# A change to a kernel

A Trainium2 kernel in raw Bass. Each change is traced through the code before it is run; then its result is given, and at the end why.

## The inputs

From the reference program:

~~~python
kernel_name = 'mk_adaln_ffn_d2_seqx_r4_e2e80c'
~~~

The reference program's inputs, by name, type and shape:

~~~text
x: float32 [32, 64, 1024]
cond_512: float32 [32, 128]
L0_cond_weights: float32 [4, 64, 64, 3]
L0_cond_biases: float32 [4, 64]
L0_cond_mod_w: float32 [4, 64, 128]
L0_cond_mod_b: float32 [4, 64]
L0_ffn_A: float32 [64, 16, 1024]
L0_ffn_B: float32 [64, 1024, 16]
L0_ffn_Wr: float32 [64, 1024]
L1_cond_weights: float32 [4, 64, 64, 3]
L1_cond_biases: float32 [4, 64]
L1_cond_mod_w: float32 [4, 64, 128]
L1_cond_mod_b: float32 [4, 64]
L1_ffn_qweight: int32 [128, 1024]
L1_ffn_scales: float32 [1024, 1]
L1_ffn_zeros: float32 [1024, 1]
L1_ffn_bias: float32 [1024]
~~~

## The kernel

This version passes the check below. Parts that the changes do not touch are left out, as marked.

~~~python
from contextlib import ExitStack
import numpy as np
import concourse.bass as bass
import concourse.mybir as mybir
F32 = mybir.dt.float32
F32R = mybir.dt.float32r
I32 = mybir.dt.int32
ALU = mybir.AluOpType
ACT = mybir.ActivationFunctionType
AX = mybir.AxisListType
class Buffers:
    pass
B, C, D = 32, 64, 1024
STYLE = 128
P = 128
NPAIR = B // 2
H = D // 2
DOWN_PAIRS, R_PAIRS, E_PAIRS = 3, 4, 4
NE, RANK = 64, 16
KR = NE * RANK
GROUPS = ((0, 384), (384, 768), (768, NE + KR))
ONES, QCOLS = 2, 342
KT = D // P
TAPS = 3
LAYERS = 4
SCALE = 1.0 / float(np.sqrt(C * TAPS ** 2))
# ... lines 27 to 32 left out
def program(nc, t):
    with ExitStack() as outer:
        def sem(name):
            return outer.enter_context(nc.semaphore(name))
        def tensor(stack, name, shape, dt):
            return stack.enter_context(nc.sbuf_tensor(name, shape, dt))
        conv_ps = [outer.enter_context(nc.psum_tensor(f"conv_ps{i}", [P, 512], F32)) for i in range(2)]
        fold_ps = [outer.enter_context(nc.psum_tensor(f"fold_ps{i}", [P, 512], F32)) for i in range(2)]
        prod_ps = [outer.enter_context(nc.psum_tensor(f"prod_ps{i}", [P, 512], F32)) for i in range(2)]
        turn_ps = [outer.enter_context(nc.psum_tensor(f"turn_ps{i}", [P, 512], F32)) for i in range(2)]
# ... lines 43 to 48 left out
        style_tab = tensor(outer, "style_tab", [P, LAYERS, B], F32)
        demod_tab = tensor(outer, "demod_tab", [P, LAYERS, B], F32)
# ... lines 51 to 54 left out
        S = Buffers()
        S.link = sem("link")
        S.edges_clear = sem("edges_clear")
        S.edges_loaded = sem("edges_loaded")
        S.edges_copied = sem("edges_copied")
        S.ident_ready = sem("ident_ready")
        S.eps_ready = sem("eps_ready")
        S.pool_link = sem("pool_link")
        S.style_loaded, S.taps_loaded, S.cols_loaded = sem("style_loaded"), sem("taps_loaded"), sem("cols_loaded")
        S.w1_loaded, S.f3_loaded, S.w2_loaded = sem("w1_loaded"), sem("f3_loaded"), sem("w2_loaded")
        S.down_loaded, S.up_loaded, S.turn_loaded = sem("down_loaded"), sem("up_loaded"), sem("turn_loaded")
        S.down_blurred, S.up_blurred, S.turn_blurred = sem("down_blurred"), sem("up_blurred"), sem("turn_blurred")
        S.hi = {g: sem(f"hi_{g}") for g in ("w1", "f3", "f2", "turn", "w2", "down")}
        S.lo = {g: sem(f"lo_{g}") for g in ("w1", "f3", "f2", "turn", "w2", "down")}
        S.down_ready = sem("down_ready")
        S.scale3_ready = sem("scale3_ready")
        S.a_hi_ready, S.a_lo_ready = sem("a_hi_ready"), sem("a_lo_ready")
        S.style_done = sem("style_done")
        S.style_sq_ready = sem("style_sq_ready")
        S.style_tab_ready = sem("style_tab_ready")
        S.pads_ready = sem("pads_ready")
        S.tiles_cleared = sem("tiles_cleared")
        S.sides_cleared = sem("sides_cleared")
        S.down_wide = sem("down_wide")
        S.three_ready = sem("three_ready")
        S.head_blurred = {g: sem(f"head_blurred_{g}") for g in ("down", "f2", "turn")}
        S.squares_done = sem("squares_done")
        S.tables_ready = sem("tables_ready")
        S.inner_done = sem("inner_done")
        S.inner_ready = sem("inner_ready")
        S.root_ready = sem("root_ready")
        S.bias4_ready = sem("bias4_ready")
        S.edge_ready = sem("edge_ready")
        S.edge_done = sem("edge_done")
        S.edges_done = sem("edges_done")
        S.fold3_done = sem("fold3_done")
        S.fold_in_hi = sem("fold_in_hi")
        S.fold_in_ready = sem("fold_in_ready")
        S.fold3_ready = sem("fold3_ready")
        S.fold2_done = sem("fold2_done")
        S.fold3_hi = sem("fold3_hi")
        S.fold2_ready = sem("fold2_ready")
        S.fold2_lo = sem("fold2_lo")
        S.cond_done = sem("cond_done")
        S.cond_out = sem("cond_out")
        S.fold2_hi = sem("fold2_hi")
        S.xin_loaded0 = sem("xin_loaded0")
        S.xin_loaded1 = sem("xin_loaded1")
        S.layer1_done = sem("layer1_done")
        S.xin_hi = sem("xin_hi")
        S.xin_split = sem("xin_split")
        S.cond_ready = sem("cond_ready")
        S.layer1_scaled = sem("layer1_scaled")
        S.layer1_hi = sem("layer1_hi")
        S.layer1_ready = sem("layer1_ready")
        S.turned = sem("turned")
        S.xt_hi = sem("xt_hi")
        S.xt_ready = sem("xt_ready")
        S.x1_ready = sem("x1_ready")
        S.hidden_done = sem("hidden_done")
        S.gated = sem("gated")
        S.gated_turned = sem("gated_turned")
        S.hgt_ready = sem("hgt_ready")
        S.out_done = sem("out_done")
        S.top_max = sem("top_max")
        S.exp_ready = sem("exp_ready")
        S.hgt_hi = sem("hgt_hi")
        S.tail = sem("tail")
        S.res_loaded = sem("res_loaded")
        S.slot_loaded = [sem(f"slot_loaded{k}") for k in range(SLOTS)]
        S.rowsum_read = sem("rowsum_read")
        S.zeros_added = sem("zeros_added")
        S.biased = sem("biased")
        S.y_ready = sem("y_ready")
        S.x1_stored = sem("x1_stored")
        S.quant_loaded = sem("quant_loaded")
        S.consts_loaded = sem("consts_loaded")
        S.ident_clear = sem("ident_clear")
        S.ones_ready = sem("ones_ready")
        S.y_stored = sem("y_stored")
        S.last_stored = sem("last_stored")
        S.quant_ready = sem("quant_ready")
        S.nibble_ready = sem("nibble_ready")
        S.b_hi_ready = sem("b_hi_ready")
        S.b_lo_ready = sem("b_lo_ready")
        S.a_loaded = [sem(f"a_loaded{k}") for k in range(KT)]
        S.b_loaded = [sem(f"b_loaded{k}") for k in range(KT)]
        x_pairs, out_pairs = t["x"], t["out"]
        def low(out, whole, hi):
            return nc.vector.tensor_tensor(out, whole, hi.bitcast(F32), ALU.subtract)
        link_count = [0]
        def link(v, ins):
            link_count[0] += 1
            ins.then_inc(S.link, 1)
            v.wait_ge(S.link, link_count[0])
        def products(out, stationary, hi, lo, moving_hi, moving_lo):
            n = len(stationary)
            for i, w in enumerate(stationary):
                nc.tensor.matmul(out, hi(w), moving_hi(i), start=(i == 0), stop=False)
                nc.tensor.matmul(out, hi(w), moving_lo(i), start=False, stop=False)
                last = nc.tensor.matmul(out, lo(w), moving_hi(i), start=False, stop=(i == n - 1))
            return last
        def tiles(w):
            return lambda q: w[:, q, :]
        def windows(w):
            return lambda q: w[:, q * C:q * C + P]
# ... lines 161 to 175 stand in the diff
            T = lambda n, s: tensor(stack, f"L{L}_{n}", s, F32)
            s.down_three = T("down_three", [P, 4, C])
            s.down_raw, s.down_sum = T("down_raw", [P, 4, C]), T("down_sum", [P, 2, C])
        def setup_up(stack, L, s):
            T = lambda n, s: tensor(stack, f"L{L}_{n}", s, F32)
            s.up_sum, s.up = T("up_sum", [P, 2, C]), T("up", [P, 6, C])
            s.style_sq = T("style_sq", [P, LAYERS, B])
            s.var, s.root, s.newton = T("var", [P, LAYERS * B]), T("root", [P, LAYERS * B]), T("newton", [P, LAYERS * B])
        def setup_turn(stack, L, s):
            T = lambda n, s: tensor(stack, f"L{L}_{n}", s, F32)
            if not L:
                s.three = T("three", [P, P])
            s.turn_raw, s.turn_out, s.turn_in = T("turn_raw", [P, 11, C]), T("turn_out", [P, 8, C]), T("turn_in", [P, 8, C])
        def setup_edges(stack, L, s):
            T = lambda n, s, d=F32: tensor(stack, f"L{L}_{n}", s, d)
            s.w2_raw, s.turn = T("w2_raw", [P, 2 * P]), T("turn", [P, 8, C])
            s.x_edge = T("x_edge", [P, 2, B, 4])
            if not L:
                s.edge = [T("side0", [P, 2, 4, B]), T("side1", [P, 2, 3, B]), T("side2", [P, 2, 4, B])]
                s.scaled, s.turned = T("side_scaled", [P, 2, 3, B]), T("side_turned", [P, 2, 2, 2, B])
                return
            s.w2_hi, s.w2_lo = T("w2_hi", [P, 2, P], F32R), T("w2_lo", [P, 2, P], F32R)
            s.turn_hi, s.turn_lo = T("turn_hi", [P, 4, P], F32R), T("turn_lo", [P, 4, P], F32R)
            s.down_hi, s.down_lo = T("down_hi", [P, 5 * C], F32R), T("down_lo", [P, 5 * C], F32R)
            s.edge, s.edge_hi, s.edge_lo = [None] * 4, [None] * 4, [None] * 4
            for i in range(2):
                n = 4 - i
                s.edge[i], s.edge_hi[i], s.edge_lo[i] = T(f"side{i}", [P, 2, n, B]), T(f"side_hi{i}", [P, 2, n, B], F32R), T(f"side_lo{i}", [P, 2, n, B], F32R)
                s.edge[i + 2], s.edge_hi[i + 2], s.edge_lo[i + 2] = s.edge[i], s.edge_hi[i], s.edge_lo[i]
            s.scaled = T("side_scaled", [P, 2, 3, B])
        mod_b = lambda s, l: s.cols[:, l:l + 1]
        bias_of = lambda s, l: s.cols[:, LAYERS + l:LAYERS + l + 1]
        def first_loads(sp, L, s):
            sp.dma_start(s.head[:, :], t[f"L{L}_head"]).then_inc(S.style_loaded, 16)
            sp.dma_start(s.taps[:, :, :, :], t[f"L{L}_taps"]).then_inc(S.taps_loaded, 16)
            sp.dma_start(s.w1_raw[:, :], t[f"L{L}_w1"]).then_inc(S.w1_loaded, 16)
        def edge_weight_loads(sp, L, s):
            sp.dma_start(s.turn_raw[:, 3:8, :], t[f"L{L}_turn"]).then_inc(S.turn_loaded, 16)
            sp.dma_start(s.w2_raw[:, :], t[f"L{L}_w2"]).then_inc(S.w2_loaded, 16)
        def edge_loads(sp, s, samples):
            src = x_scratch.rearrange("p (two c) (f j) -> c (p two) f j", two=2, f=2)[:, samples, :, :]
            with nc.allow_non_contiguous_dma(reason="a few words of each row"):
                sp.dma_start(s.x_edge[0:C, 0, samples, 0:4], src[:, :, 0, 0:4]).then_inc(S.edges_loaded, 16)
                sp.dma_start(s.x_edge[C:P, 0, samples, 1:4], src[:, :, 1, 0:3]).then_inc(S.edges_loaded, 16)
                sp.dma_start(s.x_edge[0:C, 1, samples, 0:3], src[:, :, 0, H - 3:H]).then_inc(S.edges_loaded, 16)
                sp.dma_start(s.x_edge[C:P, 1, samples, 0:4], src[:, :, 1, H - 4:H]).then_inc(S.edges_loaded, 16)
        EDGES_LOADED = (16, 16 + 4 * 16)
        def edge_copies(v, s, bufs):
            v.wait_ge(S.x1_ready, 2 * NPAIR + 1)
            v.wait_ge(S.edges_clear, 1)
            for two in range(2):
                n = B - 2 + two
                rows = bufs.res[two * C:(two + 1) * C, :].rearrange("c (f j) -> c f j", f=2)
                nc.vector.tensor_copy(s.x_edge[0:C, 0, n, 0:4], rows[:, 0, 0:4])
                nc.vector.tensor_copy(s.x_edge[C:P, 0, n, 1:4], rows[:, 1, 0:3])
                nc.vector.tensor_copy(s.x_edge[0:C, 1, n, 0:3], rows[:, 0, H - 3:H])
                last = nc.vector.tensor_copy(s.x_edge[C:P, 1, n, 0:4], rows[:, 1, H - 4:H])
            last.then_inc(S.edges_copied, 1)
        tables_ps = (turn_ps[0], fold_ps[0])
        inner_ps = (turn_ps[1], fold_ps[0])
        def style_tensor(pe, L, s):
            pe.wait_ge(S.style_loaded, 16 * (L + 1))
            for l in range(LAYERS):
                last = nc.tensor.matmul(tables_ps[L][:, 64 + l * B:64 + (l + 1) * B], s.mod_wT[:, l, :], s.style_T, start=True, stop=True)
            last.then_inc(S.style_done, 1)
# ... lines 241 to 253 stand in the diff
        def tile_group(s, group):
            if group == "w1":
                return flat2(w1_hi), flat2(w1_lo), s.w1_raw[:, :]
            if group == "f3":
                return flat2(fold3_hi), flat2(fold3_lo), s.f3_raw[:, :]
            if group == "f2":
                return fold2_hi[:, :], fold2_lo[:, :], flat2(s.up)
            if group == "w2":
                return flat2(s.w2_hi), flat2(s.w2_lo), s.w2_raw[:, :]
            if group == "turn":
                return flat2(s.turn_hi), flat2(s.turn_lo), flat2(s.turn)
            return s.down_hi[:, :], s.down_lo[:, :], flat2(s.down)
        def tile_hi(L, s, group):
            hi, _, raw = tile_group(s, group)
            scale = SCALE if group in ("w1", "f3", "w2") else 1.0
            nc.scalar.activation(hi, raw, ACT.Identity, scale=scale).then_inc(S.hi[group], 1)
        def raw_lo(v, L, s, group):
            hi, lo, raw = tile_group(s, group)
            v.wait_ge(S.hi[group], L + 1 if group in FOLD_GROUPS else L)
            nc.vector.scalar_tensor_tensor(out=lo, in0=raw, scalar=SCALE, in1=hi.bitcast(F32), op0=ALU.mult, op1=ALU.subtract).then_inc(S.lo[group], 1)
        def blurred_lo(pool, L, s, group):
            hi, lo, blurred = tile_group(s, group)
            pool.wait_ge(S.hi[group], L + 1 if group in FOLD_GROUPS else L)
            nc.gpsimd.tensor_tensor(lo, blurred, hi.bitcast(F32), ALU.subtract).then_inc(S.lo[group], 1)
        def act_down(act, L, s):
            act.wait_ge(S.down_blurred, L)
            nc.scalar.activation(down_T[:, :, :], s.down[:, 1:4, :], ACT.Identity).then_inc(S.down_ready, 1)
        def act_root(act, L, s):
# ... lines 282 to 284 left out
            nc.scalar.activation(s.root[:, :], tables_ps[L][:, 256:256 + LAYERS * B], ACT.Sqrt, bias=eps_col[:, 0:1],
# ... lines 286 to 310 left out
        def head_turn(act, s):
            act.wait_ge(S.head_blurred["turn"], 1)
            blocks = head_ps["turn"][:, :].rearrange("p (h j c) -> p h j c", h=2, j=4)
            for n, two in enumerate((slice(0, 4, 3), slice(2, 0, -1))):
                last = nc.scalar.activation(s.turn[:, 4 * n:4 * n + 4, :].rearrange("p (h j) c -> p h j c", h=2), blocks[:, ::-1, two, :],
# ... lines 316 to 325 left out
        def head_edge_tensor(pe, s, layer):
            sides = lambda ps, j: ps[:, 0:2 * j * B].rearrange("p (s j) -> p s j", s=2)
            part = lambda k, i, j: s.edge[k][:, :, i:i + j, :].rearrange("p s j b -> p s (j b)")
            def sums(out, stationary, moving):
# ... lines 330 to 334 left out
            if layer in (0, 2):
# ... lines 336 to 338 left out
                last = sums(sides(prod_ps[0], 3), [raw[:, i * P:(i + 1) * P] for i in range(2)], [part(layer, i, 3) for i in range(2)])
            elif layer == 1:
                pe.wait_ge(S.turn_blurred, 1)
                w = s.turn[:, :, :].rearrange("p q c -> p (q c)")
                for m in range(2):
                    last = sums(sides(prod_ps[m], 2), [w[:, (2 * m + i) * P:(2 * m + i + 1) * P] for i in range(2)], [part(1, i, 2) for i in range(2)])
            else:
                pe.wait_ge(S.down_wide, 1)
                w = s.down[:, :, :].rearrange("p q c -> p (q c)")
                for side in range(2):
                    last = sums(prod_ps[1][:, side * B:(side + 1) * B], [w[:, q * C:q * C + P] for q in (2 + side, 1 + side, side)],
                                [s.edge[1][:, side, i, :] for i in range(3)])
            last.then_inc(S.edge_done, 1)
        def head_edge_vector(v, s, step):
            V = nc.vector
            lo_half, hi_half = slice(0, C), slice(C, P)
            def wide(tab, like, rows=slice(0, P)):
                return tab[rows, :].unsqueeze(1).broadcast_to([rows.stop - rows.start, like, B])
            six = lambda ap: ap[:, :, :, :].rearrange("p s j b -> p (s j) b")
            blocks = lambda ps, n: ps[:, 0:n * B].rearrange("p (j b) -> p j b", b=B)
            if step == 0:
                v.wait_ge(S.edges_loaded, 16)
                for side in range(2):
                    last = V.tensor_tensor(s.edge[0][:, side, :, :], s.x_edge[:, side, :, :].rearrange("p b j -> p j b"),
                                           wide(style_tab[:, 0, :], 4), ALU.mult)
                last.then_inc(S.edge_ready, 1)
            if step == 1:
# ... lines 366 to 368 left out
                link(v, V.scalar_tensor_tensor(out=six(s.scaled), in0=blocks(prod_ps[0], 6), scalar=SCALE, in1=wide(scale1, 6), op0=ALU.mult, op1=ALU.mult))
                for side, rows, src, dst in ((0, lo_half, slice(0, 3), slice(0, 3)), (0, hi_half, slice(0, 2), slice(1, 3)),
                                             (1, lo_half, slice(1, 3), slice(0, 2)), (1, hi_half, slice(0, 3), slice(0, 3))):
                    last = V.tensor_tensor(s.edge[1][rows, side, dst, :], s.scaled[rows, side, src, :], wide(bias1, src.stop - src.start, rows), ALU.add)
                last.then_inc(S.edge_ready, 1)
            if step == 2:
# ... lines 375 to 377 left out
                link(v, last)
                for m, side, rows, src, dst in ((0, 0, lo_half, slice(0, 2), slice(0, 3, 2)), (0, 0, hi_half, slice(0, 1), slice(2, 3)),
                                                (0, 1, lo_half, slice(1, 2), slice(1, 2)), (0, 1, hi_half, slice(0, 2), slice(1, 4, 2)),
                                                (1, 0, slice(0, P), slice(0, 2), slice(1, 4, 2)), (1, 1, slice(0, P), slice(0, 2), slice(0, 3, 2))):
                    last = V.tensor_tensor(s.edge[2][rows, side, dst, :], s.turned[rows, m, side, src, :], wide(s.bias2, len(range(4)[src]), rows), ALU.add)
                link(v, last)
                V.tensor_tensor(s.edge[2][lo_half, 0, 0, :], s.edge[2][lo_half, 0, 0, :], s.edge2[lo_half, :], ALU.add)
                V.tensor_tensor(s.edge[2][hi_half, 1, 3, :], s.edge[2][hi_half, 1, 3, :], s.edge2[hi_half, :], ALU.add).then_inc(S.edge_ready, 1)
            if step == 3:
                v.wait_ge(S.edge_done, 3)
                link(v, V.scalar_tensor_tensor(out=six(s.scaled), in0=blocks(prod_ps[0], 6), scalar=SCALE, in1=wide(scale3, 6), op0=ALU.mult, op1=ALU.mult))
                V.tensor_tensor(six(s.edge[1]), six(s.scaled), wide(s.bias3, 6), ALU.add).then_inc(S.edge_ready, 1)
            if step == 4:
                v.wait_ge(S.edge_done, 4)
                link(v, V.tensor_tensor(cond_edge[:, :, :], blocks(prod_ps[1], 2), wide(demod_tab[:, 3, :], 2), ALU.mult))
                V.tensor_scalar(cond_edge[:, :, :], cond_edge[:, :, :], bias_of(s, 3), None, ALU.add).then_inc(S.edges_done, 1)
# ... lines 394 to 409 left out
        def blur_down(pool, L, s):
            G = nc.gpsimd
            pool.wait_ge(S.down_loaded, 16 * (L + 1))
            pool_link(pool, G.tensor_scalar(s.down_three[:, :, :], s.down_raw[:, :, :], 3 * SCALE / 8, None, ALU.mult))
            pool_link(pool, G.tensor_scalar(s.down_raw[:, :, :], s.down_raw[:, :, :], SCALE / 8, None, ALU.mult))
            G.tensor_tensor(s.down[:, 1:4:2, :], s.down_three[:, 0:4:3, :], s.down_raw[:, 1:3, :], ALU.add)
            pool_link(pool, G.tensor_tensor(s.down_sum[:, :, :], s.down_three[:, 1:3, :], s.down_raw[:, 0:4:3, :], ALU.add))
            G.tensor_tensor(s.down[:, 2, :], s.down_sum[:, 0, :], s.down_sum[:, 1, :], ALU.add).then_inc(S.down_blurred, 1)
        def blur_up(pool, L, s):
            G = nc.gpsimd
            pool.wait_ge(S.up_loaded, 16 * (L + 1))
            pool_link(pool, G.tensor_scalar(s.up[:, 1:5, :], s.up[:, 1:5, :], SCALE / 4, None, ALU.mult))
            G.tensor_tensor(s.up_sum[:, 0, :], s.up[:, 3, :], s.up[:, 1, :], ALU.add)
            pool_link(pool, G.tensor_tensor(s.up_sum[:, 1, :], s.up[:, 2, :], s.up[:, 4, :], ALU.add))
            pool_link(pool, G.tensor_scalar(s.up_sum[:, :, :], s.up_sum[:, :, :], 3.0, None, ALU.mult))
            G.tensor_tensor(s.up[:, 2:4, :], s.up_sum[:, :, :], s.up[:, 2:4, :], ALU.add).then_inc(S.up_blurred, 1)
        def blur_turn(pool, L, s):
            G = nc.gpsimd
            pool.wait_ge(S.turn_loaded, 16 * (L + 1))
            pool_link(pool, G.tensor_scalar(s.turn_raw[:, 3:8, :], s.turn_raw[:, 3:8, :], SCALE / 4, None, ALU.mult))
            z = lambda shift: s.turn_raw[:, 3 - shift:11 - shift, :]
            G.tensor_tensor(s.turn_out[:, :, :], z(0), z(3), ALU.add)
            pool_link(pool, G.tensor_tensor(s.turn_in[:, :, :], z(1), z(2), ALU.add))
            pool_link(pool, G.tensor_scalar(s.turn_in[:, :, :], s.turn_in[:, :, :], 3.0, None, ALU.mult))
            for tile, (first, second) in enumerate(TURN_TILES):
                two = slice(first, second + 1, second - first) if second > first else slice(first, second - 1 if second else None, second - first)
                last = G.tensor_tensor(s.turn[:, 2 * tile:2 * tile + 2, :], s.turn_in[:, two, :], s.turn_out[:, two, :], ALU.add)
            last.then_inc(S.turn_blurred, 1)
        def sums_vector(v, L, s):
# ... lines 439 to 453 stand in the diff
            v.wait_ge(S.cols_loaded, 16 * (L + 1))
            for l in range(LAYERS):
                last = V.tensor_scalar(style_tab[:, l, :], tables_ps[L][:, 64 + l * B:64 + (l + 1) * B], mod_b(s, l), None, ALU.add)
            link(v, last)
            v.sem_inc(S.style_tab_ready, 1)
            V.tensor_tensor(s.style_sq[:, :, :], style_tab[:, :, :], style_tab[:, :, :], ALU.mult).then_inc(S.style_sq_ready, 1)
        def tables_vector(v, L, s):
            n = L + 1
            V = nc.vector
            v.wait_ge(S.root_ready, n)
            demod = demod_tab[:, :, :].rearrange("o l b -> o (l b)")
            V.tensor_scalar(s.var[:, :], tables_ps[L][:, 256:256 + LAYERS * B], SCALE * SCALE, EPS, ALU.mult, ALU.add)
            link(v, V.reciprocal(demod, s.root[:, :]))
            link(v, V.tensor_tensor(s.newton[:, :], demod, demod, ALU.mult))
            link(v, V.tensor_tensor(s.newton[:, :], s.newton[:, :], s.var[:, :], ALU.mult))
            link(v, V.tensor_scalar(s.newton[:, :], s.newton[:, :], -0.5, 1.5, ALU.mult, ALU.add))
            link(v, V.tensor_tensor(demod, demod, s.newton[:, :], ALU.mult))
            st, de = (lambda l: style_tab[:, l, :]), (lambda l: demod_tab[:, l, :])
            bi = lambda l: bias_of(s, l)
            V.tensor_tensor(scale3[:, :], de(2), st(3), ALU.mult).then_inc(S.scale3_ready, 1)
            V.tensor_tensor(scale1[:, :], de(0), de(1), ALU.mult)
            V.tensor_scalar(bias1[:, :], de(1), bi(0), None, ALU.mult)
            V.tensor_tensor(scale2[:, :], st(1), st(2), ALU.mult).then_inc(S.tables_ready, 1)
            if L:
                bias_vector(v, L, s)
        def bias_vector(v, L, s):
            V = nc.vector
            st = lambda l: style_tab[:, l, :]
            bi = lambda l: bias_of(s, l)
            V.tensor_scalar(s.bias2[:, :], st(2), bi(1), 2.0, ALU.mult, ALU.mult).then_inc(S.inner_ready, 1)
            V.tensor_scalar(s.edge2[:, :], st(2), bi(1), -0.25, ALU.mult, ALU.mult)
            link(v, V.tensor_scalar(s.bias3[:, :], st(3), bi(2), None, ALU.mult))
        def inner_vector(v, L, s, step):
            V = nc.vector
            v.wait_ge(S.inner_done, 2 * L + step + 1)
            if step == 0:
                link(v, V.tensor_tensor(s.inner[:, :], inner_ps[L][:, 0:B], scale3[:, :], ALU.mult))
                V.scalar_tensor_tensor(out=s.inner[:, :], in0=s.inner[:, :], scalar=SCALE, in1=s.bias3[:, :], op0=ALU.mult, op1=ALU.add).then_inc(S.inner_ready, 1)
            else:
                link(v, V.scalar_tensor_tensor(out=bias4[:, :], in0=inner_ps[L][:, B:2 * B], scalar=SCALE, in1=demod_tab[:, 3, :], op0=ALU.mult, op1=ALU.mult))
                V.tensor_scalar(bias4[:, :], bias4[:, :], bias_of(s, 3), None, ALU.add).then_inc(S.bias4_ready, 1)
# ... lines 495 to 512 left out
        def edge_vector(v, L, s, step):
            V = nc.vector
            lo_half, hi_half = slice(0, C), slice(C, P)
            def wide(tab, like, rows=slice(0, P)):
                return tab[rows, :].unsqueeze(1).broadcast_to([rows.stop - rows.start, like, B])
            def parts(k):
                everything = lambda w: w[k][:, :, :, :].rearrange("p s j b -> p (s j b)")
                link(v, V.tensor_copy(everything(s.edge_hi), everything(s.edge)))
                low(everything(s.edge_lo), everything(s.edge), everything(s.edge_hi)).then_inc(S.edge_ready, 1)
            if step == 0:
# ... lines 523 to 527 left out
                for side in range(2):
                    last = V.tensor_tensor(s.edge[0][:, side, :, :], s.x_edge[:, side, :, :].rearrange("p b j -> p j b"),
                                           wide(style_tab[:, 0, :], 4), ALU.mult)
                link(v, last)
                parts(0)
            if step == 1:
                v.wait_ge(S.edge_done, 4 * L + 1)
                link(v, V.tensor_tensor(s.scaled[:, :, :, :].rearrange("p s j b -> p (s j) b"), prod_ps[0][:, 0:6 * B].rearrange("p (j b) -> p j b", b=B),
                                        wide(scale1, 6), ALU.mult))
                for side, rows, src, dst in ((0, lo_half, slice(0, 3), slice(0, 3)), (0, hi_half, slice(0, 2), slice(1, 3)),
                                             (1, lo_half, slice(1, 3), slice(0, 2)), (1, hi_half, slice(0, 3), slice(0, 3))):
                    last = V.tensor_tensor(s.edge[1][rows, side, dst, :], s.scaled[rows, side, src, :], wide(bias1, src.stop - src.start, rows), ALU.add)
                link(v, last)
                parts(1)
            if step == 2:
                v.wait_ge(S.edge_done, 4 * L + 2)
                link(v, V.memset(s.edge[2][:, :, :, :], 0.0))
                for m in range(2):
# ... lines 546 to 548 left out
                    link(v, last)
                    moves = [((0, lo_half, slice(0, 2), slice(0, 3, 2)), (0, hi_half, slice(0, 1), slice(2, 3)),
                              (1, lo_half, slice(1, 2), slice(1, 2)), (1, hi_half, slice(0, 2), slice(1, 4, 2))),
                             ((0, slice(0, P), slice(0, 2), slice(1, 4, 2)), (1, slice(0, P), slice(0, 2), slice(0, 3, 2)))][m]
                    for side, rows, src, dst in moves:
                        last = V.tensor_tensor(s.edge[2][rows, side, dst, :], s.scaled[rows, side, src, :], wide(s.bias2, src.stop - src.start, rows), ALU.add)
                    link(v, last)
                V.tensor_tensor(s.edge[2][lo_half, 0, 0, :], s.edge[2][lo_half, 0, 0, :], s.edge2[lo_half, :], ALU.add)
                link(v, V.tensor_tensor(s.edge[2][hi_half, 1, 3, :], s.edge[2][hi_half, 1, 3, :], s.edge2[hi_half, :], ALU.add))
                parts(2)
            if step == 3:
                v.wait_ge(S.edge_done, 4 * L + 3)
                six = lambda ap: ap[:, :, :, :].rearrange("p s j b -> p (s j) b")
                link(v, V.tensor_tensor(six(s.scaled), prod_ps[0][:, 0:6 * B].rearrange("p (j b) -> p j b", b=B), wide(scale3, 6), ALU.mult))
                link(v, V.tensor_tensor(six(s.edge[3]), six(s.scaled), wide(s.bias3, 6), ALU.add))
                parts(3)
            if step == 4:
                v.wait_ge(S.edge_done, 4 * L + 4)
                link(v, V.tensor_tensor(cond_edge[:, :, :], prod_ps[1][:, 0:2 * B].rearrange("p (s b) -> p s b", s=2), wide(demod_tab[:, 3, :], 2), ALU.mult))
                V.tensor_scalar(cond_edge[:, :, :], cond_edge[:, :, :], bias_of(s, 3), None, ALU.add).then_inc(S.edges_done, 1)
# ... lines 569 to 571 left out
        def conv_buffers(b):
            T = lambda n, s, d=F32R: tensor(outer, n, s, d)
            b.x_hi, b.x_lo = [T(f"x_hi{a}", [P, H + 1]) for a in range(2)], [T(f"x_lo{a}", [P, H + 1]) for a in range(2)]
            b.h_hi, b.h_lo = [T(f"h_hi{a}", [P, H + 3]) for a in range(2)], [T(f"h_lo{a}", [P, H + 3]) for a in range(2)]
            with ExitStack() as stage:
                setup_down(stage, 1, set1)
            b.v_hi, b.v_lo = T("v_hi", [P, DOWN_PAIRS, 2, C]), T("v_lo", [P, DOWN_PAIRS, 2, C])
            with ExitStack() as stage:
                setup_up(stage, 1, set1)
            b.r_hi, b.r_lo = T("r_hi", [P, R_PAIRS, 2, C]), T("r_lo", [P, R_PAIRS, 2, C])
            b.e_hi, b.e_lo = T("e_hi", [P, E_PAIRS, 2, P]), T("e_lo", [P, E_PAIRS, 2, P])
# ... lines 583 to 665 left out
        def act_split(act, c, a, bufs, first=False):
# ... lines 667 to 672 left out
            nc.scalar.activation(bufs.x_hi[a][:, :], x_in[a][:, :], ACT.Identity, scale=at(style_tab[:, 0, :], c, a, bufs)).then_inc(S.xin_hi, 1)
        def dve_split(v, c, a, bufs, first=False):
# ... lines 675 to 678 left out
            sc = at(style_tab[:, 0, :], c, a, bufs)
# ... lines 680 to 709 left out
        def act_cond(act, c, a, bufs):
            act.wait_ge(S.cond_done, 2 * c + a + 1)
            act.nop(nofuse=True)
            nc.scalar.activation(bufs.cond[:, a, 1:H - 1], conv_ps[a][:, 1:H - 1], ACT.Identity, bias=at(bias4, c, a, bufs),
                                 scale=at(demod_tab[:, LAYERS - 1, :], c, a, bufs)).then_inc(S.cond_out, 1)
# ... lines 715 to 727 left out
        def pe_turn(pe, f, bufs, packed):
            for a in range(2):
                pe.wait_ge(S.cond_ready, 2 * f + a + 1)
                for j in range(4):
                    cols = slice(j, H, 4) if packed else slice(j * P, (j + 1) * P)
                    last = nc.tensor.transpose(turn_ps[a][:, j * P:(j + 1) * P], bufs.cond[:, a, cols], ident[:, :])
# ... lines 734 to 745 left out
        def pe_hidden_hi(pe, f, chunk, end, bufs):
# ... lines 747 to 749 left out
            for k in range(chunk, end):
                pe.wait_ge(S.a_hi_ready, k + 1)
                for n in range(3):
                    cols = slice(*GROUPS[n])
                    for w in (bufs.xt_hi, bufs.xt_lo):
                        nc.tensor.matmul(hidden_ps[n][:, 0:cols.stop - cols.start], w[:, k, :], bufs.a_hi[:, k, cols],
                                         start=(k == 0 and w is bufs.xt_hi), stop=False)
        def pe_hidden_lo(pe, f, n, bufs):
            cols = slice(*GROUPS[n])
            out = hidden_ps[n][:, 0:cols.stop - cols.start]
            for k in range(KT):
                if n == 0:
                    pe.wait_ge(S.a_lo_ready, k + 1)
                last = nc.tensor.matmul(out, bufs.xt_hi[:, k, :], bufs.a_lo[:, k, cols], start=False, stop=(k == KT - 1))
            last.then_inc(S.hidden_done, 1)
        def pe_hidden(pe, f, n, bufs):
# ... lines 766 to 768 left out
            cols = slice(*GROUPS[n])
            out = hidden_ps[n][:, 0:cols.stop - cols.start]
            for k in range(KT):
                nc.tensor.matmul(out, bufs.xt_hi[:, k, :], bufs.a_hi[:, k, cols], start=(k == 0), stop=False)
                nc.tensor.matmul(out, bufs.xt_hi[:, k, :], bufs.a_lo[:, k, cols], start=False, stop=False)
                last = nc.tensor.matmul(out, bufs.xt_lo[:, k, :], bufs.a_hi[:, k, cols], start=False, stop=(k == KT - 1))
# ... lines 775 to 781 left out
        def pe_adapter_out_hi(pe, f, bufs, n):
            pe.wait_ge(S.hgt_ready, 2 * f + 2)
            cols = slice(n * 512, (n + 1) * 512)
            for k in range(KT):
                if n == 0:
                    pe.wait_ge(S.b_hi_ready, k + 1)
                for w in (bufs.xt_hi, bufs.xt_lo):
                    nc.tensor.matmul(prod_ps[n][:, :], w[:, k, :], bufs.b_hi[:, k, cols], start=(k == 0 and w is bufs.xt_hi), stop=False)
        def pe_adapter_out_lo(pe, f, bufs, n):
            cols = slice(n * 512, (n + 1) * 512)
            for k in range(KT):
                if n == 0:
                    pe.wait_ge(S.b_lo_ready, k + 1)
                last = nc.tensor.matmul(prod_ps[n][:, :], bufs.xt_hi[:, k, :], bufs.b_lo[:, k, cols], start=False, stop=(k == KT - 1))
            last.then_inc(S.out_done, 1)
        def pe_adapter_out(pe, f, bufs, n):
            pe.wait_ge(S.hgt_ready, 2 * f + 2)
            cols = slice(n * 512, (n + 1) * 512)
            for k in range(KT):
                nc.tensor.matmul(prod_ps[n][:, :], bufs.xt_hi[:, k, :], bufs.b_hi[:, k, cols], start=(k == 0), stop=False)
                nc.tensor.matmul(prod_ps[n][:, :], bufs.xt_hi[:, k, :], bufs.b_lo[:, k, cols], start=False, stop=False)
                last = nc.tensor.matmul(prod_ps[n][:, :], bufs.xt_lo[:, k, :], bufs.b_hi[:, k, cols], start=False, stop=(k == KT - 1))
# ... lines 804 to 813 left out
        def dve_route(v, f, bufs):
            V = nc.vector
            n = [0]
            def step(ins):
# ... lines 818 to 822 left out
            step(V.tensor_copy(bufs.scores[:, :], hidden_ps[0][:, 0:NE]))
            step(V.max(bufs.top[:, 0:8], bufs.scores[:, :]))
            V.tensor_scalar(bufs.neg_max[:, :], bufs.top[:, 0:1], -1.0, None, ALU.mult).then_inc(S.top_max, 1)
            step(V.match_replace(bufs.rest[:, :], bufs.top[:, 0:8], bufs.scores[:, :], LOWEST))
            step(V.max(bufs.top[:, 8:16], bufs.rest[:, :]))
            step(V.match_replace(bufs.rest2[:, :], bufs.top[:, 8:16], bufs.rest[:, :], LOWEST))
            step(V.tensor_tensor(bufs.chosen[:, :], bufs.rest2[:, :], bufs.scores[:, :], ALU.is_lt))
            v.wait_ge(S.exp_ready, f + 1)
            step(V.tensor_tensor(bufs.gate[:, :], bufs.gate_exp[:, :], bufs.chosen[:, :], ALU.mult))
            step(V.tensor_reduce(bufs.norm[:, 0:1], bufs.gate[:, :], AX.X, ALU.add))
            step(V.reciprocal(bufs.norm[:, 1:2], bufs.norm[:, 0:1]))
            V.tensor_scalar(bufs.norm[:, 2:3], bufs.norm[:, 1:2], LORA_SCALE, None, ALU.mult)
        def dve_gate(v, f, n, bufs):
            v.wait_ge(S.hidden_done, 3 * f + n + 1)
            by_rank = lambda ap: ap.rearrange("p (r k) -> p r k", k=NE)
            first, end = max(GROUPS[n][0], NE), GROUPS[n][1]
            shift = GROUPS[n][0]
            nc.vector.tensor_tensor(by_rank(bufs.gated[:, first - NE:end - NE]), by_rank(hidden_ps[n][:, first - shift:end - shift]),
                                    bufs.gate[:, :].unsqueeze(1).broadcast_to([P, (end - first) // NE, NE]), ALU.mult).then_inc(S.gated, 1)
# ... lines 842 to 846 left out
        def dve_first_residual(v, f, bufs):
            v.wait_ge(S.res_loaded, 16 * (f + 1))
            for n in range(2):
                cols = slice(n * 512, (n + 1) * 512)
                v.wait_ge(S.out_done, 2 * f + n + 1)
                nc.vector.scalar_tensor_tensor(out=bufs.res[:, cols], in0=prod_ps[n][:, :], scalar=bufs.norm[:, 2:3], in1=bufs.res[:, cols],
                                               op0=ALU.mult, op1=ALU.add).then_inc(S.x1_ready, 1)
        def evicted(f, n=0):
            return 2 * NPAIR + 3 * (f - NPAIR) + n + 1
        def pe_quant(pe, f, n, bufs, apart=False):
# ... lines 857 to 860 left out
            cols = slice(n * QCOLS, (n + 1) * QCOLS)
            out = (conv_ps[0] if apart and n == 2 else hidden_ps[n])[:, 0:QCOLS]
            for k in range(KT):
                nc.tensor.matmul(out, bufs.xt_hi[:, k, :], bufs.quant[:, k, cols], start=(k == 0), stop=False)
                last = nc.tensor.matmul(out, bufs.xt_lo[:, k, :], bufs.quant[:, k, cols], start=False, stop=(k == KT - 1))
            last.then_inc(S.out_done, 1)
        def dve_second_residual(v, f, bufs, apart=False, last=False):
            g = f - NPAIR
            thirds = [slice(max(n * QCOLS, ONES) - ONES, (n + 1) * QCOLS - ONES) for n in range(3)]
# ... lines 870 to 872 left out
            for n, cols in enumerate(thirds):
# ... lines 874 to 876 left out
                nc.vector.tensor_tensor(bufs.scaled[:, cols], ps[:, QCOLS - (cols.stop - cols.start):QCOLS], bufs.scales[:, cols], ALU.mult).then_inc(S.x1_ready, 1)
                if n == 0:
                    v.wait_ge(S.rowsum_read, g + 2)
                    nc.vector.scalar_tensor_tensor(out=bufs.res[:, :], in0=bufs.zeros[:, :], scalar=bufs.neg_sum[:, 0:1], in1=bufs.res[:, :],
                                                   op0=ALU.mult, op1=ALU.add).then_inc(S.zeros_added, 1)
                    if last:
                        v.wait_ge(S.zeros_added, g + 1)
                if last:
                    v.wait_ge(S.x1_ready, evicted(f, n + 1))
                    nc.vector.tensor_tensor(bufs.res[:, cols], bufs.res[:, cols], bufs.scaled[:, cols], ALU.add).then_inc(S.y_ready, 1)
            if not last:
                v.wait_ge(S.zeros_added, g + 1)
                v.wait_ge(S.x1_ready, evicted(f, 3))
                nc.vector.tensor_tensor(bufs.res[:, :], bufs.res[:, :], bufs.scaled[:, :], ALU.add).then_inc(S.y_ready, 1)
        set0, set1 = Buffers(), Buffers()
# ... lines 892 to 944 left out
        def act_chunks(act, first, end, loaded, raw, hi, ready):
            for k in range(first, end):
                act.wait_ge(loaded[k], 16)
                nc.scalar.activation(hi[:, k, :], raw[:, k, :], ACT.Identity).then_inc(ready, 1)
        def act_a(act, first, end):
            act_chunks(act, first, end, S.a_loaded, a_raw, buf0.a_hi, S.a_hi_ready)
        def act_b(act, first, end):
            act_chunks(act, first, end, S.b_loaded, b_raw, buf0.b_hi, S.b_hi_ready)
        def dve_a(v, first, end):
            for k in range(first, end):
                v.wait_ge(S.a_hi_ready, k + 1)
                low(buf0.a_lo[:, k, :], a_raw[:, k, :], buf0.a_hi[:, k, :]).then_inc(S.a_lo_ready, 1)
        def dve_b(v, first, end):
            for k in range(first, end):
                v.wait_ge(S.b_hi_ready, k + 1)
                low(buf0.b_lo[:, k, :], b_raw[:, k, :], buf0.b_hi[:, k, :]).then_inc(S.b_lo_ready, 1)
        def dve_nibbles(v, first, end):
            for k in range(first, end):
# ... lines 963 to 965 left out
        def act_nibbles(act, first, end):
            for k in range(first, end):
                act.wait_ge(S.nibble_ready, k + 1)
                nc.scalar.activation(quant[:, k, ONES:], nibble[k % 2][:, :], ACT.Identity).then_inc(S.quant_ready, 1)
        def sp_sample(sp, pair, a):
            rows = pair[a * C:(a + 1) * C, :]
            done = (S.xin_loaded0, S.xin_loaded1)[a]
            sp.dma_start(x_in[a][0:C, 0:H], rows[:, 0:H]).then_inc(done, 16)
            sp.dma_start(x_in[a][C:P, 1:H + 1], rows[:, H:D]).then_inc(done, 16)
# ... lines 975 to 979 left out
        def _(sp):
            sp.dma_start(set0.head[:, :], t["L0_head"]).then_inc(S.style_loaded, 16)
            sp.dma_start(set0.taps[:, :, :, :], t["L0_taps"]).then_inc(S.taps_loaded, 16)
            sp.dma_start(set0.cols[:, :], t["L0_cols"]).then_inc(S.cols_loaded, 16)
# ... lines 984 to 1005 left out
            sp.dma_start(set1.cols[:, :], t["L1_cols"]).then_inc(S.cols_loaded, 16)
# ... lines 1007 to 1023 left out
            edge_loads(sp, set1, slice(0, B - 2))
# ... lines 1025 to 1033 left out
            for n in range(3):
                cols = slice(max(n * QCOLS, ONES) - ONES, (n + 1) * QCOLS - ONES)
                sp.wait_ge(S.y_ready, NPAIR + n)
                sp.dma_start(out_pairs[NPAIR - 1][:, cols], buf1[(END - 1) % SLOTS].res[:, cols]).then_inc(S.last_stored, 16)
            sp.wait_ge(S.last_stored, 48)
        @block.gpsimd
        def _(pool):
# ... lines 1041 to 1077 left out
            def add_bias(slot, loads):
                b = buf1[slot]
                pool.wait_ge(S.slot_loaded[slot], 16 * loads)
                nc.gpsimd.tensor_tensor(b.res[:, :], b.res[:, :], b.bias[:, :], ALU.add).then_inc(S.biased, 1)
# ... lines 1082 to 1405 left out
                act_fold2(act, c, bufs)
                if not last:
                    split(c + 1, bufs)
                    act_fold_start(act, c + 1, bufs)
                for a in range(2):
                    act_cond(act, c, a, bufs)
                    act_ends(act, c, a, bufs)
                    if last and a == 0:
                        act_turn(act, i + 1, slot(i + 1))
            loops = (END - FIRST - 1 - AHEAD) // SLOTS
            with act.Fori(0, loops - 1) as n:
                for j in range(SLOTS):
                    second_step(SLOTS * n + (FIRST + 1 + j), buf1[(FIRST + 1 + j) % SLOTS])
            for j in range(SLOTS):
                f = FIRST + 1 + SLOTS * (loops - 1) + j
                second_step(f, slot(f), last=(j == SLOTS - 1))
            for f in range(END - AHEAD + 1, END):
                act_turn(act, f, slot(f))
        @block.vector
        def _(v):
            v.sem_inc(S.x1_ready, 1)
            v.sem_inc(S.rowsum_read, 1)
            for a in range(2):
                nc.vector.memset(x_in[a][0:C, H:H + 1], 0.0)
                pads = nc.vector.memset(x_in[a][C:P, 0:1], 0.0)
            pads.then_inc(S.pads_ready, 1)
            def split(c, bufs, first=False):
                for a in range(2):
                    dve_split(v, c, a, bufs, first)
            dve_pads(v, conv)
            nc.vector.memset(set0.edge[1][C:P, 0, 0, :], 0.0)
            nc.vector.memset(set0.edge[1][0:C, 1, 2, :], 0.0)
            nc.vector.memset(set0.edge[2][:, :, :, :], 0.0)
            nc.vector.memset(set0.down[:, 0:5:4, :], 0.0).then_inc(S.sides_cleared, 1)
            sums_vector(v, 0, set0)
            style_vector(v, 0, set0)
            head_edge_vector(v, set0, 0)
            raw_lo(v, 0, set0, "w1")
            tap_sums_vector(v, set0)
            dve_split(v, 0, 0, buf0, True)
            raw_lo(v, 0, set0, "f3")
            tables_vector(v, 0, set0)
            dve_fold_start(v, 0, buf0)
            dve_split(v, 0, 1, buf0, True)
            bias_vector(v, 0, set0)
            head_lo(v, set0)
            head_edge_vector(v, set0, 1)
            dve_fold3(v, 0, buf0)
            dve_layer1(v, 0, 0, buf0)
            inner_vector(v, 0, set0, 0)
            dve_fold2(v, 0, buf0)
            inner_vector(v, 0, set0, 1)
            head_edge_vector(v, set0, 2)
            dve_layer1(v, 0, 1, buf0)
            head_edge_vector(v, set0, 3)
            split(1, buf0)
            dve_a(v, 0, 1)
            head_edge_vector(v, set0, 4)
            dve_fold_start(v, 1, buf0)
            def first_step(i, first=False, conv=buf0):
# ... lines 1466 to 1580 left out
                dve_second_residual(v, i, bufs)
                if last:
                    dve_turn(v, i + 1, slot(i + 1))
            loops = (END - FIRST - 1 - AHEAD) // SLOTS
            with v.Fori(0, loops - 1) as n:
                for j in range(SLOTS):
                    second_step(SLOTS * n + (FIRST + 1 + j), buf1[(FIRST + 1 + j) % SLOTS])
            for j in range(SLOTS):
                f = FIRST + 1 + SLOTS * (loops - 1) + j
                second_step(f, slot(f), last=(j == SLOTS - 1))
            f = END - AHEAD
            dve_turn(v, f + 1, slot(f + 1))
            dve_second_residual(v, f, slot(f), True)
            dve_turn(v, f + 2, slot(f + 2))
            dve_second_residual(v, f + 1, slot(f + 1), True)
            dve_second_residual(v, f + 2, slot(f + 2), True, last=True)
def polyphase(a):
    return np.concatenate([a[..., 0::2], a[..., 1::2]], axis=-1)
def shifted(w, offsets):
    return np.stack([w[:, :, k] if 0 <= k < TAPS else np.zeros_like(w[:, :, 0]) for k in offsets])
def level_arrays(cond, w, biases, mod_w, mod_b):
    halves = lambda make: np.concatenate([make(0), make(1)], axis=0)
    twice = lambda m: np.concatenate([m, m], axis=-1)
    head = np.concatenate([cond.T] + [twice(mod_w[l].T) for l in range(LAYERS)], axis=1)
    cols = np.concatenate([twice(mod_b).T, twice(biases).T], axis=1)
    by_in = lambda l, offsets: shifted(w[l], offsets).transpose(2, 0, 1)
    by_out = lambda l, offsets: shifted(w[l], offsets).transpose(1, 0, 2)
# ... lines 1608 to 1614 stand in the diff
        "down": halves(lambda j: by_in(3, [m - 3 + j for m in (5, 4, 3, 2)])),
        "turn": halves(lambda g: by_out(1, [m - 2 + 2 * g for m in range(5)])),
    }
def lay_out(inputs):
    a = {k: np.asarray(v) for k, v in inputs.items()}
    x = polyphase(a["x"])
    out = {"x": x.reshape(NPAIR, P, D)}
    even, odd, pad = x[:, :, 0:H], x[:, :, H:D], np.zeros_like(x[:, :, 0:1])
    sides = lambda first, last: np.stack([np.concatenate(first, axis=2), np.concatenate(last, axis=2)], axis=1).transpose(2, 1, 0, 3)
    out["x_edge"] = np.concatenate([sides([even[:, :, 0:4]], [even[:, :, H - 3:H], pad]),
                                    sides([pad, odd[:, :, 0:3]], [odd[:, :, H - 4:H]])], axis=0)
    for L in range(2):
        g = [a[f"L{L}_cond_{n}"] for n in ("weights", "biases", "mod_w", "mod_b")]
        out.update({f"L{L}_{n}": v for n, v in level_arrays(a["cond_512"], *g).items()})
    rows = lambda m: m.reshape(m.shape[0], KT // 2, P, 2).transpose(2, 1, 3, 0).reshape(P, KT, m.shape[0])
    out["adapter_in"] = np.concatenate([rows(a["L0_ffn_Wr"]), rows(a["L0_ffn_A"].transpose(1, 0, 2).reshape(KR, D))], axis=2)
    b = polyphase(a["L0_ffn_B"].transpose(0, 2, 1))
    out["adapter_out"] = b.reshape(NE, KT, 2, D).transpose(2, 0, 1, 3).reshape(P, KT, D)
    out["L1_ffn_qweight"] = polyphase(a["L1_ffn_qweight"])
    for n in ("scales", "zeros", "bias"):
        out[f"L1_ffn_{n}"] = polyphase(a[f"L1_ffn_{n}"].reshape(1, D))
    return out
def kernel(**inputs):
    import concourse.bacc as bacc
    from concourse.bass_utils import run_bass_kernel_spmd
    nc = bacc.Bacc("TRN2", target_bir_lowering=False, num_devices=1)
    arrays, tensors = {}, {}
# ... lines 1642 to 1648 left out
    y = result.results[0]["out_x"].reshape(B, C, 2, H)
    return np.ascontiguousarray(y.transpose(0, 1, 3, 2)).reshape(B, C, D)
~~~

## The check

Each version is built for the chip and then run in the instruction-level simulator with its race detector on. The run must end, and the outputs must be finite and agree with the reference within bounds. A version can fail by a data race, a semaphore race, a deadlock, NaN or inf, wrong values, a read of memory that it has not written, or a refusal by the build. The simulator fills memory that was never written with NaN and refuses most reads of bytes that still belong to an earlier tile.

## Change 1, to the kernel above

~~~diff
--- before.py
+++ after.py
@@ -161,15 +161,15 @@
         def setup_inputs(stack, L, s):
             T = lambda n, s: tensor(stack, f"L{L}_{n}", s, F32)
             s.level = L
-            s.head, s.taps = T("head", [STYLE, B + LAYERS * 2 * C]), T("taps", [C, LAYERS, C, TAPS])
+            s.head, s.taps = T("head", [STYLE, B + LAYERS * 2 * C]), T("taps", [P, LAYERS // 2, C, TAPS])
             s.w1_raw, s.f3_raw = [T(n, [P, 2 * P]) for n in ("w1_raw", "f3_raw")]
-            s.squares = s.taps if L else T("squares", [C, LAYERS, C, TAPS])
+            s.squares = s.taps if L else T("squares", [P, LAYERS // 2, C, TAPS])
             s.style_T = s.head[:, 0:B]
             s.mod_wT = s.head[:, B:].rearrange("k (l m) -> k l m", l=LAYERS)
         def setup_kept(stack, L, s):
             T = lambda n, s: tensor(stack, f"L{L}_{n}", s, F32)
             s.cols = T("cols", [P, 2 * LAYERS])
-            s.wsum_T = T("wsum_T", [C, LAYERS + 2, 2, C])
+            s.wsum_T = T("wsum_T", [P, LAYERS, 2, C])
             s.bias2, s.edge2, s.bias3, s.inner = T("bias2", [P, B]), T("edge2", [P, B]), T("bias3", [P, B]), T("inner", [P, B])
             s.down = T("down", [P, 5, C])
         def setup_down(stack, L, s):
@@ -241,13 +241,14 @@
         def squares_tensor(pe, L, s):
             pe.wait_ge(S.style_sq_ready, L + 1)
             for l in range(LAYERS):
-                last = nc.tensor.matmul(tables_ps[L][:, 256 + l * B:256 + (l + 1) * B], s.wsum_T[:, l].rearrange("i two o -> i (two o)"),
-                                        s.style_sq[0:C, l, :], start=True, stop=True)
+                rows = slice(l // 2 * C, (l // 2 + 1) * C)
+                last = nc.tensor.matmul(tables_ps[L][:, 256 + l * B:256 + (l + 1) * B], s.wsum_T[rows, l % 2].rearrange("i two o -> i (two o)"),
+                                        s.style_sq[rows, l, :], start=True, stop=True)
             last.then_inc(S.squares_done, 1)
         def inner_tensor(pe, L, s, step):
             pe.wait_ge(S.inner_ready, 2 * L + step + 1)
-            nc.tensor.matmul(inner_ps[L][:, step * B:(step + 1) * B], s.wsum_T[:, LAYERS + step].rearrange("i two o -> i (two o)"),
-                             (s.bias2, s.inner)[step][0:C, :], start=True, stop=True).then_inc(S.inner_done, 1)
+            nc.tensor.matmul(inner_ps[L][:, step * B:(step + 1) * B], s.wsum_T[C:P, 2 + step].rearrange("i two o -> i (two o)"),
+                             (s.bias2, s.inner)[step][C:P, :], start=True, stop=True).then_inc(S.inner_done, 1)
         FOLD_GROUPS = ("w1", "f3", "f2")
         TURN_TILES = ((4, 7), (0, 3), (6, 5), (2, 1))
         flat2 = lambda w: w[:, :, :].rearrange("p q m -> p (q m)")
@@ -439,15 +440,16 @@
             V = nc.vector
             v.wait_ge(S.taps_loaded, 16 * (L + 1))
             if L:
-                link(v, V.tensor_reduce(s.wsum_T[:, LAYERS:, 0, :], s.taps[:, 2:4, :, :], AX.X, ALU.add))
+                link(v, V.tensor_reduce(s.wsum_T[C:P, 2:4, 0, :], s.taps[C:P, :, :, :], AX.X, ALU.add))
             link(v, V.tensor_tensor(s.squares[:, :, :, :], s.taps[:, :, :, :], s.taps[:, :, :, :], ALU.mult))
-            link(v, V.tensor_reduce(s.wsum_T[:, 0:LAYERS, 0, :], s.squares[:, :, :, :], AX.X, ALU.add))
-            end = LAYERS + 2 if L else LAYERS
-            V.tensor_copy(s.wsum_T[:, 0:end, 1, :], s.wsum_T[:, 0:end, 0, :])
+            link(v, V.tensor_reduce(s.wsum_T[:, 0:2, 0, :], s.squares[:, :, :, :], AX.X, ALU.add))
+            V.tensor_copy(s.wsum_T[:, 0:2, 1, :], s.wsum_T[:, 0:2, 0, :])
+            if L:
+                V.tensor_copy(s.wsum_T[C:P, 2:4, 1, :], s.wsum_T[C:P, 2:4, 0, :])
         def tap_sums_vector(v, s):
             V = nc.vector
-            link(v, V.tensor_reduce(s.wsum_T[:, LAYERS:, 0, :], s.taps[:, 2:4, :, :], AX.X, ALU.add))
-            V.tensor_copy(s.wsum_T[:, LAYERS:, 1, :], s.wsum_T[:, LAYERS:, 0, :])
+            link(v, V.tensor_reduce(s.wsum_T[C:P, 2:4, 0, :], s.taps[C:P, :, :, :], AX.X, ALU.add))
+            V.tensor_copy(s.wsum_T[C:P, 2:4, 1, :], s.wsum_T[C:P, 2:4, 0, :])
         def style_vector(v, L, s):
             V = nc.vector
             v.wait_ge(S.style_done, L + 1)
@@ -1608,7 +1610,7 @@
     flat = lambda a: a.reshape(P, -1)
     same = lambda l: flat(halves(lambda j: by_in(l, [1 + 2 * q - f - j for q in range(2) for f in range(2)])))
     return {
-        "head": head, "cols": cols, "taps": w.transpose(2, 0, 1, 3),
+        "head": head, "cols": cols, "taps": w.reshape(2, 2, C, C, TAPS).transpose(0, 3, 1, 2, 4).reshape(P, 2, C, TAPS),
         "w1": same(0), "w2": same(2),
         "f3": flat(halves(lambda g: by_out(2, [2 * n + f - g for n in range(2) for f in range(2)]))),
         "up": halves(lambda j: by_in(1, [m - 3 + j for m in (2, 4, 3, 5)])),
~~~

### Trace

1. Hunks, in order.
 - `setup_inputs`: `taps` and L0 `squares` go from [64, 4, 64, 3] to [128, 2, 64, 3], which is 3072 B to 1536 B per partition.
 - `setup_kept`: `wsum_T` goes from [64, 6, 2, 64] to [128, 4, 2, 64], which is 3072 B to 2048 B.
 - `squares_tensor`: operands use rows 0:64 for l=0,1 and rows 64:128 for l=2,3. The output columns of `tables_ps[L]` are unchanged.
 - `inner_tensor`: operands come from rows 64:128, slots 2 and 3.
 - `sums_vector`, `tap_sums_vector`: reductions and copies are re-sliced, with one more copy at L=1.
 - `level_arrays`: host layout of `taps`.

2. Does the host layout put layer l where the device reads it? `w.reshape(2, 2, C, C, TAPS)` has axes (l//2, l%2, out, in, tap). `transpose(0, 3, 1, 2, 4)` gives (l//2, in, l%2, out, tap), and the reshape gives partition (l//2)*64 + in. Layer 0 is at rows 0:64 slot 0, layer 1 at rows 0:64 slot 1, layer 2 at rows 64:128 slot 0, and layer 3 at rows 64:128 slot 1. The load `sp.dma_start(set0.taps[:, :, :, :], t["L0_taps"])` then has [128, 2, 64, 3] on both sides, provided the DRAM shape follows the array; that declaration is left out. The load is still one DMA of 16, so `taps_loaded` at 16*(L+1) keeps its count.

3. Squares on the vector engine. The multiply covers 128 x 2 x 64 x 3. The reduction over X yields [128, 2, 64], matching `wsum_T[:, 0:2, 0, :]`. The copy fills `[:, 0:2, 1, :]`. Each read follows a `link` on its writer, so the same-engine read-after-write has a semaphore wait.

4. Plain sums. At L=1, `squares` is `taps`, so the in-place product destroys the taps. The reduction of `s.taps[C:P, :, :, :]` comes first and is linked. It gives layers 2 and 3 in `wsum_T[C:P, 2:4, 0, :]`, shape [64, 2, 64]. The later copy to `[C:P, 2:4, 1, :]` reads those linked bytes. At L=0, `squares` is separate, so `tap_sums_vector` still finds raw taps. Both operands there start at partition 64.

5. Is anything read that nobody writes? `wsum_T[0:C, 2:4]` is never written now. `squares_tensor` reads slots 0:2 of either half, and `inner_tensor` reads `s.wsum_T[C:P, 2 + step]` only. The unwritten part has no reader among the printed lines.

6. Do rows 64:128 of the moving operands hold what rows 0:64 held? `head` uses `twice(mod_w[l].T)`, so `style_tensor` writes 128 output rows with the halves equal, and `cols` uses `twice(mod_b).T`. `style_tab` and `style_sq` therefore repeat on both halves. `bias2` is a full-width product of `st(2)` and the doubled `bi(1)`. `inner` comes from a 128-row product whose stationary has both `two` copies, times full-width `scale3`, plus full-width `bias3`. The values agree in both halves.

7. The inner products by number: step 0 takes slot 2, rows 64:128, which is layer 2; step 1 takes slot 3, layer 3. The former slots were `LAYERS + step` over `taps[:, 2:4]`, the same layers. The wait `inner_ready >= 2*L + step + 1` is kept: its step-0 increment is on the `bias2` instruction, issued after the copy in `tap_sums_vector` at L=0. VectorE is a strict FIFO and links intervene, so the added L=1 copy also precedes that increment. The squares matmuls wait on `style_sq_ready`, incremented after the links in `style_vector`.

8. Legality. Both matmul operands start at partition 64 with K=64, a supported 32-row-aligned position, and the stationary is 64 x 128 contiguous elements. The output [128, 32] fp32 starts at partition 0. The count of increments on `squares_done` stays one.

9. Space and addresses. Every resized tensor shrinks, so capacity is not at risk. Later tensors in those stacks move, and buffers that reuse a released stage could lie over different set1 tensors. The calls of `setup_inputs` and `setup_kept` are in left-out lines, so this cannot be decided here.

10. What does the TensorE pair at l=1 and l=2 do? Trips: l=0 uses rows 0:64 and writes columns 256:288; l=1 uses rows 0:64 and writes 288:320; l=2 uses rows 64:128 and writes 320:352; l=3 uses rows 64:128 and writes 352:384. All four land in `tables_ps[L]`, one 2 KiB bank (512 fp32), in all four output quadrants. Before the change every one used `s.style_sq[0:C, l, :]`, row tile 0.

11. Does something separate l=1 from l=2? The loop body has no wait; the only one is `pe.wait_ge(S.style_sq_ready, L + 1)` before the loop, and the only increment is after l=3. The Trainium skill's TensorE page says matmuls start and complete in program order, but matmuls on distinct row groups overlap, with starts about 4 ns apart. Queue order therefore does not keep the two streams apart.

12. Is that overlap a fault although the columns are disjoint? The skill's PSUM page says different row tiles may not access one PSUM bank at the same time and that software must synchronise them. It reports that two such TensorE writes into one bank and quadrant raise a collision from 4 fp32 columns up. Here each writes 32 columns. The l=1 to l=2 boundary meets that condition at L=0, and again at L=1.

13. Does `inner_tensor` add another case? Each step is a single matmul on row tile 64. `inner_ps[0]` is `turn_ps[1]`, and its step 1 waits for a vector result of step 0. At L=1 it shares `fold_ps[0]` with the tables, but its first wait is on `bias2`, after `root_ready`. The lines of `act_root` that should wait on the squares are left out. No second close pair is visible.

14. Weighing. Arithmetic, layout, initialisation and semaphores close. The riskiest new access is l=2 in `squares_tensor`, writing the bank that l=1, on another row tile, may still be writing; no printed line closes it. The remaining doubt is whether the simulator models row tiles as concurrent or takes queue order between matmuls as enough. Moved overlays are a smaller risk of the same class. The forecast is a PSUM bank conflict at the first `squares_tensor`, with a pass nearly as likely.

Verdict before the run: it fails with a data race (chance of passing: 46 in 100).

### Result

The version failed with a data race.

~~~text
PsumBankConflict: PSUM bank conflict (core 0): PE WRITE(turn_ps0) and the earlier PE WRITE(turn_ps0) both use PSUM bank 6, partitions 0-31, and nothing orders them: the earlier instruction is PE instruction #12 and engine PE is only synchronized with PE instructions through #4. PSUM collision: two Tensor Engine matmuls from different row tiles (stationary operands at SBUF partitions 0 and 64, tiling mode 64x128) write the same PSUM bank quadrant (partitions 0-127 and 0-127) without ordering. The PE array runs different row tiles of one tiling mode concurrently; on trn2 this is NRT error 1004 (PSUM_COLLISION) at 4 or more fp32 columns per matmul and silently wrong sums at 1-2 columns.
Prior Instruction I-425 :  PE Matmult out=[dt.float32@turn_ps0_set+288:[[512, 128], [1, 32]]] in=[dt.float32@L0_style_sq_set+32:[[128, 64], [1, 32]], dt.float32@L0_wsum_T_set+128:[[512, 64], [1, 128]]] start_tensor_calc=True stop_tensor_calc=True tile_size=(64, 128) tile_position=(0, 0) 
Current Instruction I-426 :  PE Matmult out=[dt.float32@turn_ps0_set+320:[[512, 128], [1, 32]]] in=[dt.float32@L0_style_sq_set+8256:[[128, 64], [1, 32]], dt.float32@L0_wsum_T_set+32768:[[512, 64], [1, 128]]] start_tensor_calc=True stop_tensor_calc=True tile_size=(64, 128) tile_position=(64, 0) 
~~~

## Trying a fix

Steps 10 to 12 found it. I-425 is `l=1` (column 288, row tile 0) and I-426 is `l=2` (column 320, row tile 64), both in bank 6 of `turn_ps0`. The repair here makes `l=2` wait for `l=1` to complete; `squares_done` must keep its count.

~~~diff
--- before.py
+++ after.py
@@ -80,4 +80,5 @@
         S.head_blurred = {g: sem(f"head_blurred_{g}") for g in ("down", "f2", "turn")}
         S.squares_done = sem("squares_done")
+        S.squares_half = sem("squares_half")
         S.tables_ready = sem("tables_ready")
         S.inner_done = sem("inner_done")
@@ -243,4 +244,7 @@
             for l in range(LAYERS):
                 rows = slice(l // 2 * C, (l // 2 + 1) * C)
+                if l == LAYERS // 2:
+                    last.then_inc(S.squares_half, 1)
+                    pe.wait_ge(S.squares_half, L + 1)
                 last = nc.tensor.matmul(tables_ps[L][:, 256 + l * B:256 + (l + 1) * B], s.wsum_T[rows, l % 2].rearrange("i two o -> i (two o)"),
                                         s.style_sq[rows, l, :], start=True, stop=True)
~~~

At `l=2`, `last` is still the `l=1` matmul, so its completion increments `squares_half` and TensorE waits for 1 at L=0 and 2 at L=1. Matmuls complete in order, so `l=0` is covered too. The new semaphore has no other user and cannot deadlock. The remaining risk is a fault that instruction #12 hid, chiefly buffers laid over the moved set1 tensors. Chance of passing: 84 in 100.

The patched version passed the check.

The run confirms that no fault remains that the check sees, the one at L=1 and the moved buffers included; the patched version was not run on a chip. The patch cures the fault: TensorE waits for the completion of l=1 before it issues l=2. It keeps the packed layout and gives up only the overlap of the two row tiles at that boundary, once per level.

## Why change 1 failed

The deciding rule is in the Trainium skill's PSUM page and in the message: different row tiles of one tiling mode may not write one bank and quadrant concurrently, and TensorE queue order does not separate them. Before the change all four matmuls read partitions 0 to 63, one row tile.

A chip would be exposed too: the page measured error 1004 from 4 fp32 columns per matmul, and these write 32. The failing version was not run on a chip.

The trace in hindsight. The forecast was right, and steps 10 to 12 decided it. Step 14's doubt, whether the simulator "takes queue order between matmuls as enough", is settled: it does not. The l=1 to l=2 pair at L=1, also named, was not reached in the failing run, and the patched version orders it with the same lines. Step 2 rested on an unseen DRAM declaration, step 9 on unseen `setup_inputs` and `setup_kept` calls, and step 13 on unseen lines of `act_root`; the failing run stopped too early to test the last two, and the patched version, which keeps all three, passed.

To carry over. When a change moves some matmul operands to another start partition with K below 128, check whether matmuls on different row tiles, adjacent or not, write the same PSUM bank and quadrant with no wait between them for the earlier one's completion; disjoint columns and queue order do not separate them.
